# A change to a kernel

A Trainium2 kernel in Tile. Each change is traced through the code before it is run; then its result is given, and at the end why.

## The inputs

From the reference program:

~~~python
kernel_name = 'mk_perceiver_d1_seqx_r4_887c45'
~~~

The reference program's inputs, by name, type and shape:

~~~text
x: float32 [16, 64, 1024]
ctx_1024: float32 [16, 1601, 256]
mask_SxS2_ff0: float32 [64, 1601]
L0_attn_w_gate: float32 [2752, 1024]
L0_attn_w_up: float32 [2752, 1024]
L0_attn_w_down: float32 [1024, 2752]
L0_ffn_router_w: float32 [8, 1024]
L0_ffn_router_b: float32 [8]
L0_ffn_A: float32 [8, 16, 1024]
L0_ffn_Bm: float32 [8, 1024, 16]
~~~

## The kernel

This version passes the check below.

~~~python
import math
from contextlib import ExitStack
import concourse.bass as bass
import concourse.tile as tile
from concourse import mybir
from concourse.masks import make_identity
from concourse._compat import with_exitstack
F32 = mybir.dt.float32
I32 = mybir.dt.int32
BF16 = mybir.dt.bfloat16
I16 = mybir.dt.int16
U8 = mybir.dt.uint8
AF = mybir.ActivationFunctionType
ALU = mybir.AluOpType
AX = mybir.AxisListType
PSUM = bass.MemoryType.PSUM
P = 128
B, S, D = 16, 64, 1024
T, C = 1601, 256
HD = 32
NT = B * S // P
NTC = (T + P - 1) // P
TL = T - (NTC - 1) * P
NCH = 4
CH = (T + NCH - 1) // NCH
I = 2752
IC = 344
NIC = I // IC
NH = D // P
NIB = (I + P - 1) // P
OC = 256
NOC = D // OC
assert I % 2 == 0
K_ZERO = I // 2
E, R = 8, 16
SCALING = 8.0 / R
EPS = 1e-5
LOWEST = -3.0e38
@with_exitstack
def tile_perceiver_layer(
    ctx: ExitStack,
    tc: tile.TileContext,
    x_in: bass.AP,
    ctx_v: bass.AP,
    ctx_t: bass.AP,
    mask: bass.AP,
    wg: bass.AP,
    wu: bass.AP,
    wd: bass.AP,
    ra: bass.AP,
    router_b: bass.AP,
    bm: bass.AP,
    out: bass.AP,
):
    nc = tc.nc
    const = ctx.enter_context(tc.tile_pool(name="const", bufs=1))
    resid = ctx.enter_context(tc.tile_pool(name="resid", bufs=1))
    small = ctx.enter_context(tc.tile_pool(name="small", bufs=4))
    ident = const.tile([P, P], F32, name="ident")
    make_identity(nc, ident)
    neg_half = const.tile([P, 1], F32, name="neg_half")
    nc.gpsimd.memset(neg_half, -0.5)
    x = [resid.tile([P, D], F32, tag=f"x{i}", name=f"x{i}") for i in range(NT)]
    class InOrder:
        def __init__(self, engine):
            self.engine = engine
        def __getattr__(self, op):
            def emit(*args, **kwargs):
                return tc.keep_in_program_order(getattr(self.engine, op)(*args, **kwargs))
            return emit
    pe, dve, act = InOrder(nc.tensor), InOrder(nc.vector), InOrder(nc.scalar)
    pool = InOrder(nc.gpsimd)
    def norm_stats(xt, scale, name):
        st = small.tile([P, 2, 6], F32, tag="st", name=f"st_{name}")
        for j in range(2):
            nc.vector.bn_stats(st[:, j, :], xt[:, j * 512 : (j + 1) * 512])
        mv = small.tile([P, 2], F32, tag="mv", name=f"mv_{name}")
        nc.vector.bn_aggr(mv, st)
        ve = small.tile([P, 1], F32, tag="ve", name=f"ve_{name}")
        nc.vector.tensor_scalar(ve, mv[:, 1:2], EPS, None, ALU.add)
        rstd = small.tile([P, 1], F32, tag="rstd", name=f"rstd_{name}")
        nc.gpsimd.tensor_tensor(rstd, ve, neg_half, ALU.pow)
        if scale != 1.0:
            scaled = small.tile([P, 1], F32, tag="rsc", name=f"rsc_{name}")
            nc.vector.tensor_scalar(scaled, rstd, scale, None, ALU.mult)
            rstd = scaled
        return mv[:, 0:1], rstd
    with (
        tc.tile_pool(name="a1", bufs=1) as a1,
        tc.tile_pool(name="kT", bufs=3) as ktp,
        tc.tile_pool(name="v", bufs=3) as vp,
        tc.tile_pool(name="qT", bufs=2) as qtp,
        tc.tile_pool(name="sc", bufs=2) as scp,
        tc.tile_pool(name="pT", bufs=8) as ptp,
        tc.tile_pool(name="oT", bufs=2) as otp,
        tc.tile_pool(name="ps_s", bufs=1, space=PSUM) as ps_s,
        tc.tile_pool(name="ps_t", bufs=3, space=PSUM) as ps_t,
        tc.tile_pool(name="ps_o", bufs=1, space=PSUM) as ps_o,
    ):
        mask2 = a1.tile([P, T], F32, name="mask2")
        qT, kv, oT, rs_tok = {}, {}, {}, {}
        def load_kv(b):
            kT = [ktp.tile([P, T], F32, tag="kT", name=f"kT{b}_{h}") for h in range(2)]
            for h in range(2):
                nc.sync.dma_start(kT[h], ctx_t[b, h * P : (h + 1) * P])
            v = [vp.tile([P, NTC, P], F32, tag="v", name=f"v{b}_{h}") for h in range(2)]
            full = (NTC - 1) * P
            for h in range(2):
                cols = ctx_v[b, :, h * P : (h + 1) * P]
                nc.sync.dma_start(
                    v[h][:, : NTC - 1, :], cols[:full].rearrange("(c p) d -> p c d", p=P)
                )
                nc.sync.dma_start(v[h][:TL, NTC - 1, :], cols[full:])
            kv[b] = kT, v
        def queries(i):
            mean, rstd = norm_stats(x[i], 1.0 / math.sqrt(HD), f"q{i}")
            xn = a1.tile([P, 2, 4, 4, HD], F32, tag="xn", name=f"xn{i}")
            xv = x[i].rearrange("p (h g r d) -> p h r g d", h=2, g=4, r=4)
            for h in range(2):
                dve.tensor_scalar(
                    xn[:, h], xv[:, h], mean, rstd, ALU.subtract, ALU.mult
                )
            return xn
        def turn_queries(i, xn):
            qt = qtp.tile([P, 2, 2, 4, S], F32, tag="qt", name=f"qt{i}")
            for h in range(2):
                pt = ps_t.tile([P, 4, P], F32, tag="pt", name=f"ptq{i}_{h}")
                for r in range(4):
                    pe.transpose(
                        pt[:, r, :], xn[:, h, r].rearrange("p g d -> p (g d)"), ident
                    )
                act.copy(
                    qt[:, h].rearrange("p b r s -> p r b s"),
                    pt.rearrange("p r (b s) -> p r b s", b=2),
                )
            qT[i] = qt
        class Group:
            def __init__(self, b, h, rh):
                self.b, self.h, self.rh = b, h, rh
                self.name = f"{b}_{h}_{rh}"
                self.sc, self.pT = {}, {}
            def scores(self, c):
                b, h, rh = self.b, self.h, self.rh
                if c == 0:
                    self.sc = [
                        scp.tile([P, T], F32, tag=f"sc{g}", name=f"sc{g}_{self.name}")
                        for g in range(4)
                    ]
                    self.mx = small.tile([P, 4, NCH], F32, tag="mx", name=f"mx_{self.name}")
                    self.sums = small.tile([P, 4], F32, tag="sums", name=f"sums_{self.name}")
                    if (h, rh) == (0, 1) and b + 1 < B:
                        load_kv(b + 1)
                t0, t1 = c * CH, min((c + 1) * CH, T)
                self.ps = [
                    ps_s.tile([P, CH], F32, tag=f"ps{g}", name=f"ps{g}_{self.name}_{c}")
                    for g in range(4)
                ]
                for g in range(4):
                    rows = slice(g * HD, (g + 1) * HD)
                    q = qT[b // 2][rows, h, b % 2, 2 * rh : 2 * rh + 2, :]
                    pe.matmul(
                        self.ps[g][:, : t1 - t0],
                        q.rearrange("p r s -> p (r s)"),
                        kv[b][0][h][rows, t0:t1],
                        start=True,
                        stop=True,
                    )
            def masked(self, c):
                t0, t1 = c * CH, min((c + 1) * CH, T)
                for g in range(4):
                    dve.tensor_tensor_reduce(
                        out=self.sc[g][:, t0:t1],
                        in0=self.ps[g][:, : t1 - t0],
                        in1=mask2[:, t0:t1],
                        scale=1.0,
                        scalar=LOWEST,
                        op0=ALU.add,
                        op1=ALU.max,
                        accum_out=self.mx[:, g, c : c + 1],
                    )
                if c == NCH - 1:
                    self.nm = small.tile([P, 4], F32, tag="nm", name=f"nm_{self.name}")
                    dve.tensor_reduce(self.nm, self.mx, AX.X, ALU.max, negate=True)
            def softmax(self, g):
                act.activation(
                    self.sc[g], self.sc[g], AF.Exp, bias=self.nm[:, g : g + 1], scale=1.0,
                    accum_out=self.sums[:, g : g + 1],
                )
            def turn(self, g):
                pT = ptp.tile([P, NTC, P], F32, tag="pT", name=f"pT{g}_{self.name}")
                self.pT[g] = pT
                copies = []
                for q in range(0, NTC, 4):
                    n = min(4, NTC - q)
                    pt = ps_t.tile([P, 4, P], F32, tag="pt", name=f"pt{g}_{self.name}_{q}")
                    for c in range(q, q + n):
                        w = min(P, T - c * P)
                        pe.transpose(
                            pt[:w, c - q, :], self.sc[g][:, c * P : c * P + w], ident
                        )
                    w = min(P, T - q * P)
                    copies.append((pT[:w, q : q + n, :], pt[:w, :n, :]))
                return copies
            def values(self, c0, c1):
                if c0 == 0:
                    self.po = ps_o.tile([P, P], F32, tag="po", name=f"po_{self.name}")
                po, v = self.po, kv[self.b][1][self.h]
                for c in range(c0, c1):
                    w = min(P, T - c * P)
                    for g in range(4):
                        pe.matmul(
                            po[g * HD : (g + 1) * HD, :],
                            v[:w, c, g * HD : (g + 1) * HD],
                            self.pT[g][:w, c, :],
                            start=(c == 0),
                            stop=(c == NTC - 1),
                        )
            def keep(self):
                i, bb = self.b // 2, self.b % 2
                if bb == 0 and self.h == 0 and self.rh == 0:
                    oT[i] = otp.tile([P, 2, 4, 2, S], F32, tag="oT", name=f"oT{i}")
                    rs_tok[i] = small.tile([P, 2, 4, 4], F32, tag="rs", name=f"rs{i}")
                act.copy(
                    oT[i][:, self.h, 2 * self.rh : 2 * self.rh + 2, bb, :],
                    self.po.rearrange("p (r s) -> p r s", r=2),
                )
                for rl in range(2):
                    dve.reciprocal(
                        rs_tok[i][bb * S : (bb + 1) * S, self.h, 2 * self.rh + rl, :],
                        self.sums[rl * S : (rl + 1) * S, :],
                    )
        def finish_tile(i):
            att = a1.tile([P, 2, 4, 4, HD], F32, tag="xn", name=f"att{i}")
            for h in range(2):
                pt = ps_t.tile([P, 4, P], F32, tag="pt", name=f"pto{i}_{h}")
                for r in range(4):
                    pe.transpose(
                        pt[:, r, :], oT[i][:, h, r].rearrange("p b s -> p (b s)"), ident
                    )
                dve.tensor_tensor(
                    att[:, h],
                    pt.rearrange("p r (g d) -> p r g d", g=4),
                    rs_tok[i][:, h].unsqueeze(3).to_broadcast([P, 4, 4, HD]),
                    ALU.mult,
                )
                xv = x[i].rearrange("p (h g r d) -> p h r g d", h=2, g=4, r=4)
                nc.gpsimd.tensor_tensor(xv[:, h], xv[:, h], att[:, h], ALU.add)
        nc.sync.dma_start(x[0], x_in[0:P])
        load_kv(0)
        for half in range(2):
            nc.scalar.dma_start(mask2[half * S : (half + 1) * S, :], mask)
        groups = [Group(b, h, rh) for b in range(B) for h in range(2) for rh in range(2)]
        ng = len(groups)
        quarters = [NTC * j // 4 for j in range(5)]
        turn_queries(0, queries(0))
        for c in range(NCH):
            groups[0].scores(c)
            groups[0].masked(c)
        groups[1].scores(0)
        groups[1].masked(0)
        groups[0].softmax(0)
        for n in range(ng + 1):
            new_tile = n + 2 < ng and (n + 2) % 8 == 0
            if n % 8 == 2 and n // 8 + 1 < NT:
                i = n // 8 + 1
                nc.sync.dma_start(x[i], x_in[i * P : (i + 1) * P])
            for g in range(4):
                if new_tile and g == 2:
                    turn_queries((n + 2) // 8, xn)
                part = None
                if g < 3 and n + 1 < ng:
                    part = groups[n + 1], g + 1
                elif g == 3 and n + 2 < ng:
                    part = groups[n + 2], 0
                if part:
                    part[0].scores(part[1])
                if n < ng:
                    if g < 3:
                        groups[n].softmax(g + 1)
                    copies = groups[n].turn(g)
                if part:
                    part[0].masked(part[1])
                if g == 3 and n + 1 < ng:
                    groups[n + 1].softmax(0)
                if n < ng:
                    for j, copy in enumerate(copies):
                        act.copy(*copy) if j < 2 else dve.tensor_copy(*copy)
                if new_tile and g == 0:
                    xn = queries((n + 2) // 8)
                if n > 0:
                    done = groups[n - 1]
                    done.values(quarters[g], quarters[g + 1])
                    if g == 3:
                        done.keep()
                if g == 1 and n >= 9 and (n - 1) % 8 == 0:
                    finish_tile((n - 9) // 8)
        finish_tile(NT - 1)
    with (
        tc.tile_pool(name="ring", bufs=3) as ring,
        tc.tile_pool(name="hT", bufs=6) as htp,
        tc.tile_pool(name="s", bufs=6) as sp,
        tc.tile_pool(name="sel", bufs=1) as selp,
        tc.tile_pool(name="moe_w", bufs=1) as mw,
        tc.tile_pool(name="moe", bufs=1) as mp,
        tc.tile_pool(name="route", bufs=4) as rp,
        tc.tile_pool(name="ps_g", bufs=3, space=PSUM) as ps_g,
        tc.tile_pool(name="ps_x", bufs=3, space=PSUM) as ps_x,
        tc.tile_pool(name="ps_d", bufs=2, space=PSUM) as ps_d,
    ):
        ra_sb = mw.tile([P, NH, E + E * R], F32, name="ra_sb")
        nc.scalar.dma_start(ra_sb, ra)
        bm_sb = mw.tile([E * R, D], F32, name="bm_sb")
        nc.scalar.dma_start(bm_sb, bm)
        rb_sb = mw.tile([P, E], F32, name="rb_sb")
        nc.scalar.dma_start(rb_sb, router_b.to_broadcast([P, E]))
        plan = Plan({"pg": 3, "px": 3, "pd": 2})
        add = plan.add
        s, hT, a = {}, {}, {}
        def transposed(src, dst, rank, name, after):
            copies = []
            for g in range(2):
                box = {}
                def turn(g=g, box=box):
                    pt = ps_x.tile([P, 4, P], F32, tag="px", name=f"pt_{name}_{g}")
                    for j in range(4):
                        c = 4 * g + j
                        pe.transpose(pt[:, j, :], src()[:, c * P : (c + 1) * P], ident)
                    box["pt"] = pt
                def copy(g=g, box=box):
                    act.copy(dst()[:, 4 * g : 4 * g + 4, :], box["pt"])
                t = add("PE", 0.55, turn, after, rank, takes="px")
                copies.append(add("ACT", 0.55, copy, [t], 0, frees=t))
            return copies
        def normed(i, xn, rank, name, after):
            box = {}
            def stats():
                st = small.tile([P, 2, 6], F32, tag="st", name=f"st_{name}")
                for j in range(2):
                    dve.bn_stats(st[:, j, :], x[i][:, j * 512 : (j + 1) * 512])
                mv = small.tile([P, 2], F32, tag="mv", name=f"mv_{name}")
                dve.bn_aggr(mv, st)
                ve = small.tile([P, 1], F32, tag="ve", name=f"ve_{name}")
                dve.tensor_scalar(ve, mv[:, 1:2], EPS, None, ALU.add)
                box.update(mv=mv, ve=ve)
            def power():
                rstd = small.tile([P, 1], F32, tag="rstd", name=f"rstd_{name}")
                pool.tensor_tensor(rstd, box["ve"], neg_half, ALU.pow)
                box["rstd"] = rstd
            def scale():
                dve.tensor_scalar(
                    xn(), x[i], box["mv"][:, 0:1], box["rstd"], ALU.subtract, ALU.mult
                )
            t = add("DVE", 1.75, stats, after, rank)
            t = add("POOL", 0.6, power, [t], rank)
            return add("DVE", 0.85, scale, [t], rank)
        def widen(w_dram, pair, evacuate, engine, cost, after, rank, name):
            done = {i: [] for i in pair}
            for c in range(NIC):
                w = {}
                for i in pair:
                    box = {}
                    def unit(c=c, i=i, w=w, box=box):
                        if not w:
                            w[0] = ring.tile([P, NH, IC], F32, tag="w", name=f"w_{name}_{c}")
                            nc.sync.dma_start(w[0], w_dram[c])
                        pg = ps_g.tile([P, IC], F32, tag="pg", name=f"pg_{name}_{c}_{i}")
                        for k in range(NH):
                            pe.matmul(
                                pg, hT[i][:, k, :], w[0][:, k, :],
                                start=(k == 0), stop=(k == NH - 1),
                            )
                        box["pg"] = pg
                    def out(c=c, i=i, box=box):
                        evacuate(s[i][:, c * IC : (c + 1) * IC], box["pg"])
                    first, last = after(c, i)
                    t = add("PE", 4.65, unit, first, rank, takes="pg")
                    done[i].append(add(engine, cost, out, [t] + last, 0, frees=t))
            return done
        def gate(pair, n, rank, after):
            hs = {}
            for i in pair:
                def start(i=i):
                    s[i] = sp.tile([P, NIB * P], F32, tag="s", name=f"s{i}")
                    hT[i] = htp.tile([P, NH, P], F32, tag="hT", name=f"hT{i}")
                    pool.memset(s[i][:, I:], 0.0)
                t = add("POOL", 0.1, start, after(i), rank)
                t = normed(i, lambda i=i: s[i][:, :D], rank, f"f{i}", [t])
                hs[i] = transposed(
                    lambda i=i: s[i], lambda i=i: hT[i], rank, f"f{i}", [t]
                )
            return widen(
                wg, pair, lambda st, pg: act.activation(st, pg, AF.Silu), "ACT", 0.45,
                lambda c, i: (hs[i], []), rank, f"g{n}",
            )
        def drop_small(pair, n, gated, after):
            box = {}
            def magnitudes():
                for j, i in enumerate(pair):
                    a[j] = selp.tile([P, I], F32, tag=f"a{j}", name=f"a{i}")
                    box[f"junk{j}"] = selp.tile([P, I], U8, tag=f"junk{j}", name=f"junk{i}")
                    dve.tensor_scalar(
                        a[j].bitcast(I32), s[i][:, :I].bitcast(I32), 0x7FFFFFFF, None,
                        ALU.bitwise_and,
                    )
                cand = small.tile([P, 2], I32, tag="cand", name=f"cand{n}")
                dve.memset(cand, 1 << 30)
                box["cand"] = cand
                box["over"] = small.tile([P, 2], F32, tag="over", name=f"over{n}")
            t = add("DVE", 3.4, magnitudes, gated[pair[0]] + gated[pair[1]] + after, 1)
            for bit in range(30, -1, -1):
                def below():
                    dve.tensor_scalar(
                        box["junk0"], a[0], box["cand"][:, 0:1].bitcast(F32),
                        float(-K_ZERO), ALU.is_lt, ALU.add,
                        accum_out=box["over"][:, 0:1],
                    )
                def signs():
                    act.activation(
                        box["junk1"], a[1], AF.Sign, bias=box["cand"][:, 1:2].bitcast(F32),
                        scale=-1.0, accum_out=box["over"][:, 1:2],
                    )
                def settle(bit=bit):
                    gone = small.tile([P, 2], I32, tag="gone", name=f"gone{n}_{bit}")
                    dve.tensor_scalar(
                        gone, box["over"], 0.0, float(1 << bit), ALU.is_ge, ALU.mult
                    )
                    cand = small.tile([P, 2], I32, tag="cand", name=f"cand{n}_{bit}")
                    dve.scalar_tensor_tensor(
                        cand, box["cand"], (1 << bit) >> 1, gone,
                        ALU.bitwise_or, ALU.bitwise_xor,
                    )
                    box["cand"] = cand
                    box["over"] = small.tile([P, 2], F32, tag="over", name=f"over{n}_{bit}")
                t0 = add("DVE", 3.15, below, [t], 3)
                t1 = add("ACT", 2.8, signs, [t], 3)
                t = add("DVE", 0.35, settle, [t0, t1], 1)
            def one_short():
                short = small.tile([P, 1], F32, tag="short", name=f"short{n}")
                thr1 = box["cand"][:, 1:2]
                dve.tensor_scalar(
                    box["junk1"], a[1], thr1.bitcast(F32), float(-K_ZERO), ALU.is_le,
                    ALU.add, accum_out=short,
                )
                step = small.tile([P, 1], I32, tag="step", name=f"step{n}")
                dve.tensor_scalar(step, short, 0.0, None, ALU.is_lt)
                dve.tensor_tensor(thr1, thr1, step, ALU.add)
            t = add("DVE", 3.5, one_short, [t], 2)
            kept = {}
            for j, i in enumerate(pair):
                def balance(j=j):
                    b = small.tile([P, 1], F32, tag="bal", name=f"bal{n}_{j}")
                    act.activation(
                        box["junk1"], a[j], AF.Sign, bias=box["cand"][:, j : j + 1].bitcast(F32),
                        scale=-1.0, accum_out=b,
                    )
                    box[f"bal{j}"] = b
                def ranks(j=j):
                    thr = box["cand"][:, j : j + 1].bitcast(F32)
                    eq = box["junk0"]
                    dve.tensor_scalar(eq, a[j], thr, None, ALU.is_equal)
                    rank = selp.tile([P, I], I16, tag=f"rank{j}", name=f"rank{n}_{j}")
                    dve.tensor_tensor_scan(rank, eq, eq, 0.0, ALU.add, ALU.max)
                    box[f"rank{j}"], box[f"keep{j}"] = rank, rank.bitcast(BF16)
                def keep(j=j):
                    rank, eq = box[f"rank{j}"], box["junk0"]
                    thr = box["cand"][:, j : j + 1].bitcast(F32)
                    ties = small.tile([P, 1], F32, tag="ties", name=f"ties{n}_{j}")
                    dve.tensor_scalar(
                        ties, rank[:, I - 1 : I], box[f"bal{j}"], 0.5, ALU.subtract, ALU.mult
                    )
                    dve.scalar_tensor_tensor(eq, rank, ties, eq, ALU.is_gt, ALU.mult)
                    dve.scalar_tensor_tensor(
                        box[f"keep{j}"], a[j], thr, eq, ALU.is_gt, ALU.add
                    )
                tb = add("ACT", 2.8, balance, [t], 2)
                t = add("DVE", 7.6, ranks, [t], 2)
                t = add("DVE", 6.4, keep, [t, tb], 2)
                kept[i] = []
                for c in range(NIC):
                    def zero(c=c, i=i, j=j):
                        cols = slice(c * IC, (c + 1) * IC)
                        pool.tensor_tensor(
                            s[i][:, cols], s[i][:, cols], box[f"keep{j}"][:, cols], ALU.mult
                        )
                    kept[i].append(add("POOL", 1.0, zero, [t], 0))
            return kept, t
        def turned(pair, rank, upped):
            done = {i: [] for i in pair}
            for q in range(0, NIB, 4):
                n = min(4, NIB - q)
                last = min(NIC - 1, ((q + n) * P - 1) // IC)
                for i in pair:
                    box = {}
                    def turn(q=q, n=n, i=i, box=box):
                        pt = ps_x.tile([P, 4, P], F32, tag="px", name=f"ptd_{i}_{q}")
                        for c in range(q, q + n):
                            pe.transpose(
                                pt[:, c - q, :], s[i][:, c * P : (c + 1) * P], ident
                            )
                        box["pt"] = pt
                    def copy(q=q, n=n, i=i, box=box):
                        act.copy(
                            s[i][:, q * P : (q + n) * P],
                            box["pt"][:, :n, :].rearrange("p c t -> p (c t)"),
                        )
                    t = add("PE", 0.12 * n + 0.1, turn, upped[i][: last + 1], rank, takes="px")
                    done[i].append(add("ACT", 0.52, copy, [t], 0, frees=t))
            return done
        def down(pair, n, rank, turns):
            nb = NIB // 2
            done = {i: [] for i in pair}
            for o in range(NOC):
                box = {}
                for j in range(2):
                    for i in pair:
                        def unit(o=o, j=j, i=i, box=box):
                            if j not in box:
                                box[j] = ring.tile(
                                    [P, nb, OC], F32, tag="w", name=f"w_d{n}_{o}_{j}"
                                )
                                nc.sync.dma_start(box[j], wd[o, :, j * nb : (j + 1) * nb, :])
                            if j == 0:
                                box["pd", i] = ps_d.tile(
                                    [P, OC], F32, tag="pd", name=f"pd_{o}_{i}"
                                )
                            for c in range(nb):
                                b = j * nb + c
                                pe.matmul(
                                    box["pd", i], s[i][:, b * P : (b + 1) * P], box[j][:, c, :],
                                    start=(b == 0), stop=(b == NIB - 1),
                                )
                        def out_add(o=o, i=i, box=box):
                            xo = x[i][:, o * OC : (o + 1) * OC]
                            dve.tensor_tensor(xo, box["pd", i], xo, ALU.add)
                        quads = turns[i][: 3 if j == 0 else 6]
                        t = add("PE", 4.75, unit, quads, rank, takes="pd" if j == 0 else None)
                        if j == 0:
                            box["first", i] = t
                        else:
                            t.deps.append(box["first", i])
                            done[i].append(
                                add("DVE", 0.45, out_add, [t], 0, frees=box["first", i])
                            )
            return done
        def experts(i, after):
            box = {}
            def row(name, width=E):
                return rp.tile([P, width], F32, tag=name, name=f"{name}_{i}")
            def first_largest(v, name):
                m, eq, n, one = (
                    row(f"m{name}", 1), row(f"eq{name}"), row(f"n{name}"), row(f"one{name}"),
                )
                dve.tensor_reduce(m, v, AX.X, ALU.max)
                dve.tensor_scalar(eq, v, m, None, ALU.is_equal)
                dve.tensor_tensor_scan(n, eq, eq, 0.0, ALU.add, ALU.max)
                dve.scalar_tensor_tensor(one, n, 1.0, eq, ALU.is_equal, ALU.mult)
                return m, one
            def h3T():
                return s[i][:, D : 2 * D].rearrange("p (c t) -> p c t", c=NH)
            def logits():
                pl = ps_x.tile([P, E + E * R], F32, tag="px", name=f"pl{i}")
                for k in range(NH):
                    pe.matmul(
                        pl, h3T()[:, k, :], ra_sb[:, k, :],
                        start=(k == 0), stop=(k == NH - 1),
                    )
                box["pl"] = pl
            def biased():
                lg, nm = row("lg"), row("nm", 1)
                dve.tensor_tensor(lg, box["pl"][:, :E], rb_sb, ALU.add)
                dve.tensor_reduce(nm, lg, AX.X, ALU.max, negate=True)
                box.update(lg=lg, nm=nm)
            def exponentials():
                p, tot = row("p"), row("tot", 1)
                act.activation(
                    p, box["lg"], AF.Exp, bias=box["nm"], scale=1.0, accum_out=tot
                )
                box.update(p=p, tot=tot)
            def weigh():
                rt = row("rt", 1)
                dve.reciprocal(rt, box["tot"])
                pr = row("pr")
                dve.tensor_scalar(pr, box["p"], rt, None, ALU.mult)
                m1, one1 = first_largest(pr, "1")
                rest = row("rest")
                dve.scalar_tensor_tensor(rest, one1, -4.0, pr, ALU.mult, ALU.add)
                m2, one2 = first_largest(rest, "2")
                den, rden, sel, wt = row("den", 1), row("rden", 1), row("sel"), row("wt")
                dve.tensor_tensor(den, m1, m2, ALU.add)
                dve.reciprocal(rden, den)
                dve.tensor_tensor(sel, one1, one2, ALU.add)
                dve.scalar_tensor_tensor(wt, pr, rden, sel, ALU.mult, ALU.mult)
                hw = mp.tile([P, E, R], F32, tag="hw", name=f"hw{i}")
                dve.tensor_tensor(
                    hw,
                    box["pl"][:, E:].rearrange("p (e r) -> p e r", e=E),
                    wt.unsqueeze(2).to_broadcast([P, E, R]),
                    ALU.mult,
                )
                box["hw"] = hw
            def turn():
                ph = ps_x.tile([P, P], F32, tag="px", name=f"ph{i}")
                pe.transpose(ph, box["hw"].rearrange("p e r -> p (e r)"), ident)
                box["ph"] = ph
            def copy():
                hwT = mp.tile([E * R, P], F32, tag="hwT", name=f"hwT{i}")
                act.copy(hwT, box["ph"])
                box["hwT"] = hwT
            t = normed(i, lambda: s[i][:, :D], 1, f"m{i}", after)
            copies = transposed(lambda: s[i], h3T, 0, f"m{i}", [t])
            tl = add("PE", 2.1, logits, copies, 0, takes="px")
            t = add("DVE", 0.4, biased, [tl], 1)
            t = add("ACT", 0.5, exponentials, [t], 0)
            t = add("DVE", 3.6, weigh, [t], 1, frees=tl)
            t = add("PE", 0.2, turn, [t], 0, takes="px")
            t = add("ACT", 0.3, copy, [t], 0, frees=t)
            done = []
            for j in range(2):
                cols = slice(j * 512, (j + 1) * 512)
                def back(j=j, cols=cols):
                    py = ps_x.tile([P, 512], F32, tag="px", name=f"py{i}_{j}")
                    pe.matmul(py, box["hwT"], bm_sb[:, cols], start=True, stop=True)
                    box["py", j] = py
                def result(j=j, cols=cols):
                    dve.scalar_tensor_tensor(
                        s[i][:, cols], box["py", j], SCALING, x[i][:, cols],
                        ALU.mult, ALU.add,
                    )
                    if j == 1:
                        nc.sync.dma_start(out[i * P : (i + 1) * P, :], s[i][:, :D])
                tb = add("PE", 0.9, back, [t], 0, takes="px")
                done.append(add("DVE", 0.7, result, [tb], 0, frees=tb))
            return done
        pairs = [(i, i + 1) for i in range(0, NT, 2)]
        order = ["g0", "g1", "g2", "u0", "d0", "u1", "g3", "d1", "u2", "d2", "u3", "d3"]
        rank = {name: 10 + 10 * j for j, name in enumerate(order)}
        gated = [
            gate(pair, n, rank[f"g{n}"], lambda i: []) for n, pair in enumerate(pairs[:3])
        ]
        ends, chosen = {}, []
        for n, pair in enumerate(pairs):
            kept, t = drop_small(pair, n, gated[n], chosen)
            chosen = [t]
            upped = widen(
                wu, pair, lambda st, pg: dve.tensor_tensor(st, pg, st, ALU.mult), "DVE", 0.52,
                lambda c, i, kept=kept: (kept[i][:1], [kept[i][c]]), rank[f"u{n}"], f"u{n}",
            )
            turns = turned(pair, rank[f"u{n}"] - 1, upped)
            downed = down(pair, n, rank[f"d{n}"], turns)
            for i in pair:
                ends[i] = experts(i, downed[i])
            if n == 0:
                gated.append(
                    gate(pairs[3], 3, rank["g3"], lambda i: ends[i - 6])
                )
        plan.run()
class Plan:
    class Task:
        def __init__(self, engine, cost, emit, deps, rank, takes):
            self.engine, self.cost, self.emit = engine, cost, emit
            self.deps, self.rank, self.takes = list(deps), rank, takes
            self.freed_by, self.end = None, None
    def __init__(self, buffers):
        self.buffers, self.tasks = buffers, []
    def add(self, engine, cost, emit, deps, rank, takes=None, frees=None):
        task = self.Task(engine, cost, emit, deps, rank, takes)
        if frees:
            frees.freed_by = task
        self.tasks.append(task)
        return task
    def run(self):
        hop = 0.1
        waiting = {e: [] for e in ("PE", "DVE", "ACT", "POOL")}
        for n, task in enumerate(self.tasks):
            task.key = (task.rank, n)
            waiting[task.engine].append(task)
        for tasks in waiting.values():
            tasks.sort(key=lambda task: task.key)
        free = dict.fromkeys(waiting, 0.0)
        taken = {kind: [] for kind in self.buffers}
        now, left = 0.0, len(self.tasks)
        while left:
            started = False
            for engine, tasks in waiting.items():
                if free[engine] > now:
                    continue
                for task in tasks:
                    if any(
                        d.end is None or d.end + hop * (d.engine != engine) > now + 1e-9
                        for d in task.deps
                    ):
                        continue
                    if task.takes:
                        held = taken[task.takes]
                        count = self.buffers[task.takes]
                        if len(held) >= count:
                            by = held[-count].freed_by
                            if by.end is None or by.end + hop > now + 1e-9:
                                continue
                        held.append(task)
                    task.emit()
                    task.end = free[engine] = now + task.cost
                    tasks.remove(task)
                    left -= 1
                    started = True
                    break
            if not started:
                later = [t for t in free.values() if t > now + 1e-9]
                now = min(later + [now + hop]) if later else now + hop
def kernel(
    x,
    ctx_1024,
    mask_SxS2_ff0,
    L0_attn_w_gate,
    L0_attn_w_up,
    L0_attn_w_down,
    L0_ffn_router_w,
    L0_ffn_router_b,
    L0_ffn_A,
    L0_ffn_Bm,
):
    import numpy as np
    import concourse.bacc as bacc
    from concourse.bass_utils import run_bass_kernel_spmd
    ctx_v = np.asarray(ctx_1024)
    w_down = np.pad(np.asarray(L0_attn_w_down), ((0, 0), (0, NIB * P - I)))
    router_a = np.concatenate(
        [np.asarray(L0_ffn_router_w), np.asarray(L0_ffn_A).reshape(E * R, D)]
    )
    def wide(w):
        return np.asarray(w).reshape(NIC, IC, NH, P).transpose(0, 3, 2, 1)
    laid_out = {
        "x": np.asarray(x).reshape(B * S, D),
        "ctx_v": ctx_v,
        "ctx_t": ctx_v.transpose(0, 2, 1),
        "mask": np.asarray(mask_SxS2_ff0),
        "wg": wide(L0_attn_w_gate),
        "wu": wide(L0_attn_w_up),
        "wd": w_down.reshape(NOC, OC, NIB, P).transpose(0, 3, 2, 1),
        "ra": router_a.reshape(E + E * R, NH, P).transpose(2, 1, 0),
        "router_b": np.asarray(L0_ffn_router_b).reshape(1, E),
        "bm": np.asarray(L0_ffn_Bm).transpose(0, 2, 1).reshape(E * R, D),
    }
    nc = bacc.Bacc("TRN2", target_bir_lowering=False, num_devices=1)
    arrays, args = {}, []
    for name, a in laid_out.items():
        a = np.ascontiguousarray(a)
        arrays[f"in_{name}_dram"] = a
        dt = mybir.dt.from_np(a.dtype)
        args.append(nc.dram_tensor(f"in_{name}_dram", a.shape, dt, kind="ExternalInput").ap())
    args.append(nc.dram_tensor("out_0_dram", (B * S, D), F32, kind="ExternalOutput").ap())
    with tile.TileContext(nc) as tc:
        tile_perceiver_layer(tc, *args)
    r = run_bass_kernel_spmd(nc, [arrays], core_ids=[0])
    return np.asarray(r.results[0]["out_0_dram"]).reshape(B, S, D)
~~~

## The check

Each version is built for the chip and then run in the instruction-level simulator with its race detector on. The run must end, and the outputs must be finite and agree with the reference within bounds. A version can fail by a data race, a semaphore race, a deadlock, NaN or inf, wrong values, a read of memory that it has not written, or a refusal by the build. The simulator fills memory that was never written with NaN and refuses most reads of bytes that still belong to an earlier tile. Tile gives a tile its slot at its first write; tiles of one tag take their slots in the order in which the code first writes them, while other ready work may be reordered; a deadlock over slots is found when the kernel is built. The race detector takes semaphore waits and drains, with what follows from them, as order. Queue order serves between TensorE's matmuls and transposes, except in the row-tile case below; on another engine it does not order a compute instruction's write after an earlier compute instruction's read, whatever the distance. It also counts as data races, when nothing orders them, two engines on one PSUM bank and 32-partition quadrant, reads included; two matmuls from different row tiles of one tiling mode into one bank and quadrant; and two Pool instructions in which different Q7 cores both read or both write the same 16 partitions, the cores being counted from each operand's start partition. A wait on an engine's compute instruction covers its earlier compute instructions. Most reads of SBUF or PSUM bytes last written under another tensor's name are refused, padding included.

## Change 1, to the kernel above

~~~diff
--- before.py
+++ after.py
@@ -195,9 +195,12 @@
                     pt = ps_t.tile([P, 4, P], F32, tag="pt", name=f"pt{g}_{self.name}_{q}")
                     for c in range(q, q + n):
                         w = min(P, T - c * P)
-                        pe.transpose(
-                            pt[:w, c - q, :], self.sc[g][:, c * P : c * P + w], ident
-                        )
+                        for r in range(0, P, HD):
+                            pe.transpose(
+                                pt[:w, c - q, r : r + HD],
+                                self.sc[g][r : r + HD, c * P : c * P + w],
+                                ident[r : r + HD, r : r + HD],
+                            )
                     w = min(P, T - q * P)
                     copies.append((pT[:w, q : q + n, :], pt[:w, :n, :]))
                 return copies
~~~

### Trace

**Step 1, the hunk.** There is one hunk, in `Group.turn`. One `pe.transpose` per 128-column chunk becomes a loop `for r in range(0, P, HD)` of four transposes. Each reads `self.sc[g][r : r + HD, ...]` and `ident[r : r + HD, r : r + HD]`, and writes `pt[:w, c - q, r : r + HD]`. Tags `pt`, `pT` and `sc{g}` keep their shapes and slots; the evacuation copies are unchanged.

**Step 2, shapes and values.** T = 1601 and P = 128 give NTC = 13, so `q` takes 0, 4, 8, 12 with `n` = 4, 4, 4, 1. First trip, c = 0, w = 128, r = 0: input [32, 128], identity [32, 32], output [128, 32] at columns 0:32. Middle trip, c = 6, q = 4, r = 64: input partitions 64:96, columns 768:896; output `pt[:128, 2, 64:96]`. Last trip, c = 12, w = 1601 − 1536 = 65, r = 96: input partitions 96:128, output `pt[:65, 0, 96:128]`. The diagonal block of `ident` is itself an identity, so output column r + k holds input row r + k. The four column strips cover 0:128 exactly, so the values are the same as before if every write lands.

**Step 3, are the operands legal?** Data and identity both start at partition r, one of 0, 32, 64, 96, and the output starts at partition 0. Those are allowed row positions. `scores` already uses 32-row operands at the same four starts with `rows = slice(g * HD, (g + 1) * HD)` and 128 output partitions. Dtypes are F32 throughout, and F32 starts are multiples of 4 bytes. No refusal is visible here.

**Step 4, reads of unwritten bytes.** The copies read `pt[:w, :n, :]`. For q = 12 this is `pt[:65, :1, :]`, which the four strips fill in full. For q = 0 all four chunks and all strips are written. `sc[g]` columns to 1601 are written by `masked` and then `softmax`, and all 128 partitions of `ident` by `make_identity`. Nothing unwritten is read.

**Step 5, accumulation bits.** Does a later strip's clear harm an earlier one? The Trainium skill's PSUM page says a clear affects bits over the bank and written quadrants, not data. Each strip is written once and nothing accumulates, so the values survive. That closes the bits, but not simultaneous access.

**Step 6, which bank do the four strips share?** `pt = ps_t.tile([P, 4, P], F32, ...)` is 4 × 128 × 4 = 2048 bytes per partition, exactly one bank. At c = 0 the four outputs occupy bytes 0:128, 128:256, 256:384 and 384:512 of that bank, on partitions 0:128, so all four quadrants. At c = 12 they occupy partitions 0:65, so quadrants 0, 1 and 2, again in one bank.

**Step 7, which row tiles write there?** A transpose is a matmul with the data as one operand and the identity as the other, contracting over the input's partitions. The contraction starts at 0, 32, 64, 96 with 32 rows each, giving four row groups. Output width in partitions is the same w for all four, so the tiling mode is the same. The skill's PSUM page states that different row tiles cannot access the same bank at the same time and that software must synchronise them; two such TensorE writes into one bank and quadrant raise a collision. Disjoint columns are no escape, since the rule goes by bank and quadrant.

**Step 8, does anything order them?** The four calls follow each other on `pe`. `InOrder.emit` wraps each in `tc.keep_in_program_order`, which fixes issue order on the queue. Between these transposes into one `pt` Tile relies on queue order alone, and that does not suffice across row tiles of one tiling mode in one bank and quadrant. No printed line puts a wait on another engine between r = 0 and r = 32: the copies are emitted only after the whole quad has been turned. The pair is unordered at the first `groups[0].turn(0)`.

**Step 9, the neighbours.** `scores` also uses four row tiles, but each writes its own tile `ps{g}`, hence its own bank: 4 + 3 + 1 = 8 banks in all. `values` puts four outputs in the single `po` bank, but at partitions g·32 with full-height contraction: these are column tiles in disjoint quadrants. The full 128-row transposes in `turn_queries` and `finish_tile` had one row position. Only the new loop mixes row tiles inside one bank. The slot rotation of `pt` is unaffected, so no deadlock arises.

**Step 10, forecast.** Shapes, values and initialisation hold. The fault is four row tiles writing one PSUM bank and the same quadrants with only queue order between them, on every turn and every schedule. The race detector is expected to report it at the first quad of the first group, before any output is compared.

Verdict before the run: it fails with a data race (chance of passing: 4 in 100).

### Result

The version failed with a data race.

~~~text
PsumBankConflict: PSUM bank conflict (core 0): PE WRITE(pt0_0_0_0_0_245) and the earlier PE WRITE(pt0_0_0_0_0_245) both use PSUM bank 5, partitions 0-31, and nothing orders them: the earlier instruction is PE instruction #33 and engine PE is only synchronized with PE instructions through #28. PSUM collision: two Tensor Engine matmuls from different row tiles (stationary operands at SBUF partitions 0 and 32, tiling mode 32x128) write the same PSUM bank quadrant (partitions 0-127 and 0-127) without ordering. The PE array runs different row tiles of one tiling mode concurrently; on trn2 this is NRT error 1004 (PSUM_COLLISION) at 4 or more fp32 columns per matmul and silently wrong sums at 1-2 columns.
Prior Instruction I-246 :  PE Matmult wait:S[Activation_49]>=3 out=[dt.float32@pt0_0_0_0_0_245_set:[[512, 128], [1, 32]]] in=[dt.float32@ident_64_set:[[128, 32], [1, 32]], dt.float32@sc0_0_0_0_150_set:[[1601, 32], [1, 128]]] start_tensor_calc=True stop_tensor_calc=True is_transpose=True tile_size=(32, 128) tile_position=(0, 0) 
Current Instruction I-247 :  PE Matmult out=[dt.float32@pt0_0_0_0_0_245_set+32:[[512, 128], [1, 32]]] in=[dt.float32@ident_64_set+4128:[[128, 32], [1, 32]], dt.float32@sc0_0_0_0_150_set+51232:[[1601, 32], [1, 128]]] start_tensor_calc=True stop_tensor_calc=True is_transpose=True tile_size=(32, 128) tile_position=(32, 0) 
~~~

## Trying a fix

Steps 6 to 8 already found this fault. The message's I-246 and I-247 are the strips r = 0 and r = 32 of the first `pt`, at tile positions (0, 0) and (32, 0), both in PSUM bank 5 with only queue order between them. Repair: one `pt` per strip, holding all 13 chunks.

~~~diff
--- before.py
+++ after.py
@@ -191,17 +191,15 @@
                 self.pT[g] = pT
                 copies = []
-                for q in range(0, NTC, 4):
-                    n = min(4, NTC - q)
-                    pt = ps_t.tile([P, 4, P], F32, tag="pt", name=f"pt{g}_{self.name}_{q}")
-                    for c in range(q, q + n):
+                for r in range(0, P, HD):
+                    pt = ps_t.tile([P, NTC, HD], F32, tag="pt", name=f"pt{g}_{self.name}_{r}")
+                    for c in range(NTC):
                         w = min(P, T - c * P)
-                        for r in range(0, P, HD):
-                            pe.transpose(
-                                pt[:w, c - q, r : r + HD],
-                                self.sc[g][r : r + HD, c * P : c * P + w],
-                                ident[r : r + HD, r : r + HD],
-                            )
-                    w = min(P, T - q * P)
-                    copies.append((pT[:w, q : q + n, :], pt[:w, :n, :]))
+                        pe.transpose(
+                            pt[:w, c, :],
+                            self.sc[g][r : r + HD, c * P : c * P + w],
+                            ident[r : r + HD, r : r + HD],
+                        )
+                    copies.append((pT[:, : NTC - 1, r : r + HD], pt[:, : NTC - 1, :]))
+                    copies.append((pT[:TL, NTC - 1, r : r + HD], pt[:TL, NTC - 1, :]))
                 return copies
             def values(self, c0, c1):
@@ -288,5 +286,5 @@
                 if n < ng:
                     for j, copy in enumerate(copies):
-                        act.copy(*copy) if j < 2 else dve.tensor_copy(*copy)
+                        act.copy(*copy) if j < 4 else dve.tensor_copy(*copy)
                 if new_tile and g == 0:
                     xn = queries((n + 2) // 8)
~~~

Each bank now takes one row tile until its copies release it; 13 × 32 × 4 = 1664 bytes fit one bank. Four tiles over three slots remain: the fourth waits for the copies of an earlier one, and those do not wait for the fourth's transposes, so no cycle arises. Two engines never read one `pt`. The split at TL = 65 avoids unwritten rows. The remaining risk is a later refusal that the first collision hid, such as a 65-column, 32-row transpose. Chance of passing: 88 in 100.

The patched version passed the check.

The pass confirms the cause. The patch cures the fault: each `pt` in `turn` now takes one row tile, and the four-way split stays. It was not run on a chip. It gives up copying after four chunks: a strip's first copy now follows all 13, and a turn has eight copies instead of four. The 65-column transpose that the forecast feared passed. The change to `j < 4` was not tested alone.

## Why change 1 failed

Queue order does not separate two TensorE writes from different row tiles of one tiling mode to one bank and quadrant, whatever their columns. The rule stands in the check and the Trainium skill's PSUM page. Before the change, every transpose into a `pt` spanned 128 partitions from row position 0, so queue order sufficed. On a chip it would go wrong too: that page measured error 1004 at four or more fp32 columns, and these strips have 32.

The trace in hindsight. The forecast was right. Step 8 decided it, after steps 6 and 7 fixed the shared bank and the four row positions. Step 9 loosely speaks of full-height contraction in `values`: at the last chunk it has 65 rows, still from partition 0, so its conclusion stands. The failing run did not reach the values of steps 2 and 5. The patched version bears out the 32-row transposes against diagonal blocks of `ident`, though in another `pt` layout.

To carry over. When a transpose or matmul is split along its contraction partitions into pieces at different row positions, check that pieces of one tiling mode from different row positions do not write one PSUM bank and quadrant without a wait or an explicit drain that orders them; disjoint columns and TensorE queue order do not separate them.
